# A change to a kernel

A Trainium2 kernel in raw Bass. Each change is traced through the code before it is run; then its result is given, and at the end why.

## The inputs

From the reference program:

~~~python
kernel_name = 'mk_vit_tower_cls_d1_tok_img256_r4_22a362'
~~~

The reference program's inputs, by name, type and shape:

~~~text
x: float32 [4, 64, 64, 64]
cls_tok: float32 [1, 1, 64]
L0_tok_conv1_w: float32 [16, 64]
L0_tok_conv1_b: float32 [16]
L0_tok_bn_gamma: float32 [16]
L0_tok_bn_beta: float32 [16]
L0_tok_bn_mean: float32 [16]
L0_tok_bn_var: float32 [16]
L0_tok_conv2_w: float32 [9, 16]
L0_tok_conv2_b: float32 [9]
L0_attn_fwd_log_real: float32 [64]
L0_attn_fwd_imag: float32 [64]
L0_attn_fwd_log_Delta: float32 [64]
L0_attn_fwd_B_real: float32 [64, 64]
L0_attn_fwd_B_imag: float32 [64, 64]
L0_attn_fwd_C_real: float32 [64, 64]
L0_attn_fwd_C_imag: float32 [64, 64]
L0_attn_fwd_D: float32 [64]
L0_attn_bwd_log_real: float32 [64]
L0_attn_bwd_imag: float32 [64]
L0_attn_bwd_log_Delta: float32 [64]
L0_attn_bwd_B_real: float32 [64, 64]
L0_attn_bwd_B_imag: float32 [64, 64]
L0_attn_bwd_C_real: float32 [64, 64]
L0_attn_bwd_C_imag: float32 [64, 64]
L0_attn_bwd_D: float32 [64]
L0_ffn_W1: float32 [64, 256]
L0_ffn_b1: float32 [256]
L0_ffn_Wg: float32 [256, 8]
L0_ffn_bg: float32 [8]
L0_ffn_Wd: float32 [8, 256, 64]
L0_ffn_bd: float32 [8, 64]
~~~

## The kernel

This version passes the check below. Parts that the changes do not touch are left out, as marked.

~~~python
import math
from contextlib import ExitStack
import numpy as np
import concourse.bass as bass
from concourse import mybir
ALU = mybir.AluOpType
ACT = mybir.ActivationFunctionType
AX = mybir.AxisListType
F32 = mybir.dt.float32
F32R = mybir.dt.float32r
B, C, HW = 4, 64, 64
CR, TAPS = 16, 9
F = HW
NS = 64
HID, EX = 256, 8
PAIRS = C * HW // 2
CH = 512
# ... lines 18 to 25 left out
class Tower:
    def __init__(self, nc, ctx, arrays, out):
# ... lines 28 to 32 left out
        def sb(name, shape, dt=F32):
            return ctx.enter_context(nc.sbuf_tensor(name, shape, dt))
# ... lines 35 to 49 left out
    def add_scan(self, nc, ctx):
        def sb(name, shape, dt=F32):
            return ctx.enter_context(nc.sbuf_tensor(name, shape, dt))
        self.uC = sb("uC", [128, B])
        self.decay = sb("decay", [128, 2])
        self.tab = sb("tab", [128, 2, 2, QUADS])
        self.LV = [sb(f"LV{n}", [128, 11, 128], F32R) for n in range(2)]
        self.N = [sb(f"N{n}", [128, 2, 2, 5, F], F32R) for n in range(2)]
        self.KI = [sb(f"KI{n}", [128, 2, 2, 2, F], F32R) for n in range(2)]
    def add_norm(self, nc, ctx):
        self.nc, self.at = nc, nc.sbuf_base
        ctx.enter_context(nc.sbuf_tensor("room", [128, 4 * PAIRS * 2], F32))
        self.u = [nc.alloc_sbuf_tensor_at(f"u{n}", [128, B, 2, QUADS], F32R, offset=self.at + 16 * PAIRS * n) for n in range(2)]
    def piece(self, name, value, b, first, shape, dt):
        return self.nc.alloc_sbuf_tensor_at(name, shape, dt, offset=self.at + 16 * PAIRS * value + 4 * PAIRS * b + 4 * first)
class Matrices:
    def __init__(self, nc, ctx):
        def sb(name, shape):
            return ctx.enter_context(nc.sbuf_tensor("m_" + name, shape, F32))
        self.ysc = sb("ysc", [3 * 2 * CR, 8])
        self.raw = sb("raw", [128, 4, 2])
        self.Bm = sb("Bm", [128, 2, 2, F])
        self.S = sb("S", [128, 40, 2])
        self.turn = sb("turn", [128, 10, 2, 2])
        self.M = sb("M", [128, 2, 2, 6, F])
        self.M0 = sb("M0", [128, 2, 2, F])
        self.by_re = sb("by_re", [128, 2, F])
# ... lines 77 to 82 stand in the diff
        def view(name, shape, dt):
            at[0] += 4 * math.prod(shape[1:])
            return nc.alloc_sbuf_tensor_at("m_" + name, shape, dt, offset=at[0] - 4 * math.prod(shape[1:]))
        self.img = view("img", [128, 2, PROW], F32)
        self.conv1L = view("conv1L", [128, 3, 2 * CR], F32)
        self.conv2L = view("conv2L", [YROWS, TAPS, 128], F32R)
        self.half = view("half", [128, 2, 2, QUADS // 2], F32)
class Rows:
    ITEMS = NCH + 1
    TPI = 2 * TILES
    NH = 6
    def __init__(self, nc, ctx, g):
        def sem(name):
            return ctx.enter_context(nc.semaphore("ex_" + name))
# ... lines 97 to 134 left out
    def rest(self, i, bank):
        P, n = self.rows(i), 128 * self.columns(i)
        self.nc.scalar.copy(self.hs[i % self.NH][0:P, 0:self.groups(i), :].rearrange("p t f -> p (t f)"),
                            bank[0:P, 0:n]).then_inc(self.rested, 1)
    def minus_sum(self, v, i):
# ... lines 140 to 143 left out
        self.nc.vector.tensor_reduce(self.stat[i % 2][0:P, 0, 0:T], self.hs[i % self.NH][0:P, 0:T, :], AX.X, ALU.add,
                                     negate=True).then_inc(self.summed, 1)
    def squares(self, act, i):
# ... lines 147 to 152 left out
        for t in range(self.groups(i)):
            last = self.nc.scalar.activation(self.xn[i % 3][0:P, t, :], self.hs[i % self.NH][0:P, t, :], ACT.Square, scale=float(F),
# ... lines 155 to 157 left out
    def factor(self, pool, i):
        gp, newton = self.nc.gpsimd, self.newton
# ... lines 160 to 164 left out
        gp.tensor_scalar(var, self.stat[i % 2][0:P, 1, 0:T], 1.0 / F ** 3, LN_EPS, ALU.mult, ALU.add).then_inc(newton, 1)
        pool.wait_ge(newton, 5 * i + 1)
        gp.tensor_tensor(guess, var, self.half[0:P, 0:T], ALU.pow).then_inc(newton, 1)
        pool.wait_ge(newton, 5 * i + 2)
        gp.tensor_tensor(corr, guess, guess, ALU.mult).then_inc(newton, 1)
        pool.wait_ge(newton, 5 * i + 3)
        gp.tensor_tensor(corr, corr, var, ALU.mult).then_inc(newton, 1)
        pool.wait_ge(newton, 5 * i + 4)
        gp.tensor_scalar(corr, corr, -0.5, 1.5, ALU.mult, ALU.add).then_inc(newton, 1)
        pool.wait_ge(newton, 5 * i + 5)
        gp.tensor_tensor(out, guess, corr, ALU.mult).then_inc(self.factored, 1)
    def normalise(self, act, i):
        act.wait_ge(self.factored, i + 1)
        P = self.rows(i)
        for t in range(self.groups(i)):
            last = self.nc.scalar.activation(self.xn[i % 3][0:P, t, :], self.hs[i % self.NH][0:P, t, :], ACT.Copy,
                                             scale=self.fac[i % 4][0:P, 3, t:t + 1])
# ... lines 182 to 190 left out
    def high(self, act, i, bank):
# ... lines 192 to 194 left out
        self.nc.scalar.copy(self.u[i % 2][0][:, 0:self.cols(i)], bank[:, 0:self.cols(i)]).then_inc(self.u_high, 1)
    def low(self, v, i, bank):
        v.wait_ge(self.u_high, i + 1)
        c = slice(0, self.cols(i))
        self.nc.vector.tensor_tensor(self.u[i % 2][1][:, c], bank[:, c], self.u[i % 2][0][:, c], ALU.subtract).then_inc(self.u_made, 1)
# ... lines 200 to 216 left out
    def part(self, v, i, h, par, low, whole, high):
        v.wait_ge(self.gelued, 4 * i + 2 * h + par + 1)
        self.nc.vector.tensor_tensor(low, whole, high, ALU.subtract).then_inc(self.parted, 1)
# ... lines 220 to 233 left out
def setup(nc, g, m):
    with ExitStack() as ctx:
        def sb(name, shape, dt=F32):
            return ctx.enter_context(nc.sbuf_tensor("s0_" + name, shape, dt))
        def ps(name, shape):
            return ctx.enter_context(nc.psum_tensor("p0_" + name, shape, F32))
        def sem(name):
            return ctx.enter_context(nc.semaphore("s0_" + name))
        rows = sb("rows", [8, 2, NS])
        Cin = sb("Cin", [F, 2, 3, NS])
        sgn = sb("sgn", [128, 1])
        w1o = sb("w1o", [CR, C])
        wk = sb("wk", [TAPS, CR + 1])
        w1d = sb("w1d", [CR, 2, C])
        wkd = sb("wkd", [TAPS, YROWS])
        bn5 = sb("bn5", [CR, 5])
        spread6 = sb("spread6", [CR, 6, CR])
        w2 = sb("w2", [YROWS, TAPS])
        w2p = sb("w2p", [YROWS, 2, TAPS], F32R)
        w2s = sb("w2s", [YROWS, TAPS])
        own = sb("own", [YROWS, 2])
        pC = ps("C", [128, 4, F])
        pS = ps("S", [128, 4, 2])
# ... lines 257 to 263 stand in the diff
        pool_const = sem("pool_const")
        dve = sem("dve")
# ... lines 266 to 272 stand in the diff
        with nc.Block() as block:
            vec = nc.vector
            steps = [0]
            def count(name):
                consts[name] = steps[0]
            @block.vector
            def _(v):
                def link(ins):
                    steps[0] += 1
                    ins.then_inc(dve, 1)
                    v.wait_ge(dve, steps[0])
                def tt(o, a, b, op):
                    link(vec.tensor_tensor(o, a, b, op))
                def ts(o, a, s1, s2, op0, op1=ALU.bypass):
                    link(vec.tensor_scalar(o, a, s1, s2, op0, op1) if s2 is not None
                         else vec.tensor_scalar(o, a, s1, None, op0))
                def stt(o, a, s, b, op0, op1):
                    link(vec.scalar_tensor_tensor(out=o, in0=a, scalar=s, in1=b, op0=op0, op1=op1))
                def copy(o, a):
                    link(vec.tensor_copy(o, a))
                def fill(o, c):
# ... lines 294 to 299 stand in the diff
                v.wait_ge(pool_const, 2)
                copy(spread6[:], g.ident[0:CR, 0:CR].unsqueeze(1).broadcast_to([CR, 6, CR]))
                link(vec.tensor_reduce(own[0:96], g.ident[0:96, 0:96].rearrange("p (r i o) -> p i r o", r=3, i=2),
                                       AX.XY, ALU.add))
                copy(g.center[:], g.ident[:])
                for h in range(2):
                    s = slice(64 * h, 64 * h + 64)
                    ts(g.center[s, s], g.ident[s, s], -1.0 / F, None, ALU.add)
                v.wait_ge(conv_in, 16 * 8)
                copy(w1d[:], w1o[:].unsqueeze(1).broadcast_to([CR, 2, C]))
                copy(wkd[:, 0:6 * CR].rearrange("k (r o) -> k r o", r=6), wk[:, 0:CR].unsqueeze(1).broadcast_to([TAPS, 6, CR]))
                copy(wkd[:, 6 * CR:], wk[:, CR:].broadcast_to([TAPS, 2]))
                count("conv_laid")
                v.wait_ge(ssm_in, 16 * 8)
                copy(rows[:, 1, :], rows[:, 0, :])
                count("ssm_laid")
                v.wait_ge(w_spread, 1)
                copy(m.ysc[:, 0:5], pN[:])
                cb, ga, be, mu, va = (m.ysc[:, n:n + 1] for n in range(5))
                ts(m.ysc[:, 5:6], va, BN_EPS, None, ALU.add)
                count("bnvar")
                copy(w2[:], pB[:])
                for b2 in range(2):
                    r = slice(C * b2, C * b2 + C)
                    copy(m.conv1L[r, :, CR * b2:CR * b2 + CR], pA[r, :].unsqueeze(1).broadcast_to([C, 3, CR]))
                copy(w2p[:, 0, :], w2[:])
                tt(w2p[:, 1, :], w2[:], w2p[:, 0, :], ALU.subtract)
                copy(w2s[:], w2p[:, 0, :])
                copy(w2s[32:64], w2p[32:64, 1, :])
                b2 = slice(3 * 2 * CR, YROWS)
                ts(w2s[b2], w2p[b2, 0, :], g.ident[b2, 96:97], None, ALU.mult)
                stt(w2s[b2], w2p[b2, 1, :], g.ident[b2, 97:98], w2s[b2], ALU.mult, ALU.add)
                for i in range(2):
                    ts(m.conv2L[:, :, C * i:C * i + C], w2s[:].unsqueeze(2).broadcast_to([YROWS, TAPS, C]),
                       own[:, i:i + 1], None, ALU.mult)
                v.wait_ge(sined, 1)
                link(vec.reciprocal(m.ysc[:, 7:8], m.ysc[:, 6:7]))
                tt(m.ysc[:, 6:7], ga, m.ysc[:, 7:8], ALU.mult)
                tt(m.ysc[:, 7:8], cb, mu, ALU.subtract)
                stt(m.ysc[:, 7:8], m.ysc[:, 7:8], m.ysc[:, 6:7], be, ALU.mult, ALU.add)
                s = lambda n: S[:, n, :]
                v.wait_ge(ssm_turned, 1)
                copy(raw[:], pS[:])
                count("raw")
                imag = raw[:, 1, :]
                v.wait_ge(exped, 2)
                stt(s(2), s(0), -1.0, s(1), ALU.mult, ALU.mult)
                count("ad")
                tt(s(3), imag, s(1), ALU.mult)
                magic = 1.5 * 2.0 ** 23
                ts(s(5), s(3), 1.0 / (2 * np.pi), magic, ALU.mult, ALU.add)
                ts(s(6), s(5), -magic, None, ALU.add)
                p1 = 6.28125
                p2 = float(np.float32(2 * np.pi - p1))
                p3 = float(2 * np.pi - p1 - p2)
                stt(s(7), s(6), -p1, s(3), ALU.mult, ALU.add)
                stt(s(7), s(6), -p2, s(7), ALU.mult, ALU.add)
                stt(s(7), s(6), -p3, s(7), ALU.mult, ALU.add)
                edge = float(np.nextafter(np.float32(np.pi), np.float32(0)))
                ts(s(7), s(7), edge, -edge, ALU.min, ALU.max)
                count("angle")
                ts(s(13), s(0), -1.0, None, ALU.mult)
                tt(s(14), s(13), s(13), ALU.mult)
                tt(s(15), imag, imag, ALU.mult)
# ... lines 364 to 394 stand in the diff
                    sp.dma_start(img[:, bp, HW:HW + HW * HW],
                                 g.x[2 * bp:2 * bp + 2].rearrange("b c h w -> (b c) (h w)")).then_inc(img_in, 16)
                sp.dma_start(w1o[:, :], g.conv1_w).then_inc(conv_in, 16)
                sp.dma_start(wk[:, 0:CR], g.conv2_w).then_inc(conv_in, 16)
                sp.dma_start(wk[:, CR:CR + 1], g.conv2_b.rearrange("(k a) -> k a", a=1)).then_inc(conv_in, 16)
                for n, v in enumerate((g.conv1_b, g.bn_gamma, g.bn_beta, g.bn_mean, g.bn_var)):
                    sp.dma_start(bn5[:, n:n + 1], v.rearrange("(p a) -> p a", a=1)).then_inc(conv_in, 16)
                image(0)
                for d, (_, _, _, _, _, Cr, Ci, _) in enumerate((g.ssm_f, g.ssm_b)):
# ... lines 404 to 410 stand in the diff
                pool.wait_ge(pool_const, 1)
                nc.gpsimd.affine_select(out=g.ident[:], in_=g.ident[:], compare_op=ALU.not_equal, fill=1.0,
                                        base=0, pattern=[[-1, 128]], channel_multiplier=1).then_inc(pool_const, 1)
                nc.gpsimd.iota(g.rank[:], pattern=[[-1, EX]], base=EX, channel_multiplier=0,
                               allow_small_or_imprecise_dtypes=True)
                nc.gpsimd.memset(g.hC[:], 0.0)
                nc.gpsimd.memset(g.bgc[:], 0.0)
                nc.gpsimd.memset(g.bd8[:], 0.0)
# ... lines 419 to 424 stand in the diff
                for n, at in enumerate((0, 1, 2, 7)):
                    for d in range(2):
                        act.dma_start(rows[2 * n + d:2 * n + d + 1, 0, :], dirs[d][at].rearrange("(a p) -> a p", a=1)).then_inc(ssm_in, 16)
                act.wait_ge(dve, consts["bnvar"])
                nc.scalar.activation(m.ysc[:, 6:7], m.ysc[:, 5:6], ACT.Sqrt).then_inc(sined, 1)
                act.wait_ge(dve, consts["raw"])
                nc.scalar.activation(S[:, 0, :], raw[:, 0, :], ACT.Exp).then_inc(exped, 1)
                nc.scalar.activation(S[:, 1, :], raw[:, 2, :], ACT.Exp).then_inc(exped, 1)
                act.wait_ge(dve, consts["ad"])
                nc.scalar.activation(S[:, 4, :], S[:, 2, :], ACT.Exp).then_inc(exped, 1)
# ... lines 435 to 440 stand in the diff
                pe.wait_ge(dve, consts["conv_laid"])
                nc.tensor.transpose(pA[:], w1d[:].rearrange("o b c -> o (b c)"), g.ident[0:CR, 0:CR])
                nc.tensor.transpose(pB[:], wkd[:], g.ident[0:TAPS, 0:TAPS])
                nc.tensor.matmul(pN[:], spread6[:].rearrange("o r p -> o (r p)"), bn5[:], start=True, stop=True).then_inc(w_spread, 1)
# ... lines 445 to 451 stand in the diff
                last.then_inc(c_turned, 1)
def slot_m(d, e):
    return 4 - e if d == FWD else e
def slot_n(d, k):
    return k if d == FWD else 4 - k
def state_matrices(nc, pool, g, m, sem):
    S, turn, M = m.S, m.turn, m.M
    step = sem("step")
    gp, steps = nc.gpsimd, [0]
    def link(ins):
        steps[0] += 1
        ins.then_inc(step, 1)
        pool.wait_ge(step, steps[0])
    def tt(o, a, b, op):
        link(gp.tensor_tensor(o, a, b, op))
    def ts(o, a, s1, s2=None, op0=ALU.mult, op1=ALU.bypass):
        link(gp.tensor_scalar(o, a, s1, s2, op0, op1) if s2 is not None else gp.tensor_scalar(o, a, s1, None, op0))
    def square(to, z):
        s = lambda n: S[:, n, :]
        gp.tensor_tensor(s(32), z[:, 0, :], z[:, 1, :], ALU.mult)
        tt(S[:, 30:32, :], z, z, ALU.mult)
        gp.tensor_tensor(s(33), s(30), s(31), ALU.subtract)
        gp.tensor_scalar(s(35), s(32), 2.0, None, ALU.mult)
        tt(s(34), s(30), s(31), ALU.add)
# ... lines 476 to 481 stand in the diff
    square(turn[:, 0], S[:, 22:24, :])
    for k in range(9):
        square(turn[:, k + 1], turn[:, k])
    link(gp.memset(g.tab[:, :, 0, 0:1], 1.0))
    link(gp.memset(g.tab[:, :, 1, 0:1], 0.0))
    for k in range(QUADS.bit_length() - 1):
        n = 2 ** k
        for d in range(2):
            t, half = g.tab[:, d, :, 0:n], [m.half[:, i, :, 0:n] for i in range(2)]
            gp.tensor_scalar(half[0], t, turn[:, k, 0, d:d + 1], None, ALU.mult)
            ts(half[1], t, turn[:, k, 1, d:d + 1])
            gp.tensor_tensor(g.tab[:, d, 0, n:2 * n], half[0][:, 0], half[1][:, 1], ALU.subtract)
            tt(g.tab[:, d, 1, n:2 * n], half[0][:, 1], half[1][:, 0], ALU.add)
    turned, kept = m.by_im, m.by_re
    def times(o, a, re, im, sign):
        gp.tensor_scalar(turned[:], a, im, None, ALU.mult)
        ts(kept[:], a, re)
        gp.tensor_tensor(o[:, 0], kept[:, 0], turned[:, 1], ALU.subtract if sign > 0 else ALU.add)
        tt(o[:, 1], kept[:, 1], turned[:, 0], ALU.add if sign > 0 else ALU.subtract)
    pool.wait_ge(m.b_in, 16 * 8)
    for d in range(2):
        ts(m.Bm[64:128, d, 1, :], m.Bm[64:128, d, 1, :], -1.0)
    for d in range(2):
        col = lambda n: S[:, n, d:d + 1]
# ... lines 506 to 509 left out
        gp.tensor_copy(m.M0[:, d], at(0)[:, 0:1].broadcast_to([128, 2, F]))
        at = lambda k: m.N[:, :, d, slot_n(d, k), :]
# ... lines 512 to 514 left out
def load_rest(sp, g, m):
    for d, (_, _, _, Br, Bi, _, _, _) in enumerate((g.ssm_f, g.ssm_b)):
        sp.dma_start(m.Bm[0:64, d, 0, :], Br).then_inc(m.b_in, 16)
        sp.dma_start(m.Bm[64:128, d, 0, :], Bi).then_inc(m.b_in, 16)
        sp.dma_start(m.Bm[0:64, d, 1, :], Bi).then_inc(m.b_in, 16)
        sp.dma_start(m.Bm[64:128, d, 1, :], Br).then_inc(m.b_in, 16)
    for par in range(2):
        sp.dma_start(g.W1d[F * par:F * par + F, :], g.W1).then_inc(m.ffn_in, 16)
    sp.dma_start(g.hC[0:F, 0:1], g.cls_tok.rearrange("a b f -> f (a b)")).then_inc(m.ffn_in, 16)
    sp.dma_start(g.b1c[:], g.b1.rearrange("(h p) -> p h", p=128), allow_slow_non_contiguous=True).then_inc(m.ffn_in, 16)
    sp.dma_start(g.WgT[:], g.Wg.rearrange("(h p) e -> p h e", p=128)).then_inc(m.ffn_in, 16)
    for h in range(2):
        sp.dma_start(g.WdT[:, h], g.Wd[:, 128 * h:128 * h + 128, :].rearrange("e p f -> p e f")).then_inc(m.ffn_in, 16)
    for par in range(2):
        sp.dma_start(g.bgc[2 * EX * par:2 * EX * par + EX, :], g.bg.rearrange("(e a) -> e a", a=1)).then_inc(m.ffn_in, 16)
    for t in range(4 * TILES):
        sp.dma_start(g.bd8[EX * t:EX * t + EX, t % (2 * TILES), :], g.bd).then_inc(m.ffn_in, 16)
    sp.wait_ge(m.ffn_in, 16 * FFN_LOADS)
# ... lines 533 to 536 left out
def involution(nc, g, m):
    CPI = HW * HW // CH
    ROWS = CH // HW
    NW = 3
    PART_AT = 5
    with ExitStack() as ctx:
        def sem(name):
            return ctx.enter_context(nc.semaphore("inv_" + name))
        prod = ctx.enter_context(nc.sbuf_tensor("inv_prod", [128, TAPS, ROWS, HW], F32))
        yf = ctx.enter_context(nc.sbuf_tensor("inv_yf", [3 * 2 * CR, CH], F32))
        ysb = [ctx.enter_context(nc.sbuf_tensor(f"inv_ysb{n}", [YROWS, CH], F32R)) for n in range(2)]
        pY = ctx.enter_context(nc.psum_tensor("inv_pY", [3 * 2 * CR, CH], F32))
        pW = [ctx.enter_context(nc.psum_tensor(f"inv_pW{n}", [128, ROWS, HW], F32)) for n in range(NW)]
        pS = ctx.enter_context(nc.psum_tensor("inv_pS", [128, CH], F32))
        reduced = sem("reduced")
        relued = sem("relued")
        parted = sem("parted")
        weighed = sem("weighed")
        filtered = sem("filtered")
        added = sem("added")
        moved = sem("moved")
        onesrow = sem("onesrow")
        def tap(k):
            dh, dw = k // 3 - 1, k % 3 - 1
            lo, hi = max(0, -dw), HW - max(0, dw)
# ... lines 562 to 567 stand in the diff
                body(bp, 2 * k + 1, 1, (bp, 2 * k + 2))
                body(bp, 2 * k + 2, 0, (bp, 2 * k + 3))
            body(bp, CPI - 1, 1, (1, 0) if bp == 0 else None)
        with nc.Block() as block:
            @block.tensor
# ... lines 573 to 578 stand in the diff
                def weigh(bp, hc, u, k):
                    n = bp * CPI + hc
                    if k == 0:
                        pe.wait_ge(parted, n + 1)
                    if k >= NW or not starts(bp, hc):
                        pe.wait_ge(filtered, n * TAPS + k - NW + 1)
                    nc.tensor.matmul(pW[k % NW][:], m.conv2L[:, k, :], ysb[u][:], start=True, stop=True).then_inc(weighed, 1)
                def body(bp, hc, u, following):
                    n = bp * CPI + hc
# ... lines 588 to 593 stand in the diff
                        for j in range(4):
                            last = nc.tensor.matmul(pS[:, 128 * j:128 * j + 128], prod[:, k, 2 * j:2 * j + 2, :], g.ident[:],
# ... lines 596 to 605 stand in the diff
                for bp in range(2):
                    chunks(pe, bp, body)
            @block.scalar
            def _(act):
                act.wait_ge(onesrow, 1)
                def relu(bp, hc, u):
                    n = bp * CPI + hc
                    act.wait_ge(reduced, n + 1)
                    if not starts(bp, hc):
                        act.wait_ge(parted, n)
                    nc.scalar.activation(yf[:], pY[:], ACT.Relu, bias=m.ysc[:, 7:8], scale=m.ysc[:, 6:7])
                    if bp > 0 or not (isinstance(hc, int) and hc < 2):
                        act.wait_ge(weighed, (n - 1) * TAPS)
                    nc.scalar.activation(ysb[u][0:3 * 2 * CR, :], pY[:], ACT.Relu, bias=m.ysc[:, 7:8],
                                         scale=m.ysc[:, 6:7]).then_inc(relued, 1)
                def body(bp, hc, u, following):
                    n = bp * CPI + hc
                    if following:
                        relu(*following, 1 - u)
                    act.wait_ge(added, (n + 1) * TAPS)
                    src = pS[:].rearrange("p (j r b c) -> p r b c j", j=2, r=2, b=2)
                    dst = g.hT[:].rearrange("p b r (c j) -> p r b c j", c=C)
                    for r in range(2):
                        last = nc.scalar.copy(dst[:, r, 2 * bp:2 * bp + 2, :, bass.ds(2 * hc, 2)], src[:, r])
# ... lines 630 to 634 left out
            def _(v):
                for k in range(TAPS):
                    _, dw, lo, hi = tap(k)
                    if dw:
                        edge = prod[:, k, :, 0:1] if dw < 0 else prod[:, k, :, HW - 1:HW]
                        nc.vector.memset(edge, 0.0)
                for n in range(2):
                    last = nc.vector.memset(ysb[n][3 * 2 * CR:YROWS, :].bitcast(F32), 1.0)
                last.then_inc(onesrow, 1)
                def part(bp, hc, u):
                    v.wait_ge(relued, bp * CPI + hc + 1)
                    low = slice(2 * 2 * CR, 3 * 2 * CR)
                    nc.vector.tensor_tensor(ysb[u][low], yf[low], ysb[u][low], ALU.subtract).then_inc(parted, 1)
                def body(bp, hc, u, following):
                    n = bp * CPI + hc
                    for k in range(TAPS):
# ... lines 651 to 656 stand in the diff
                        rows = m.img[:, bp, bass.ds(hc * CH + (1 + dh) * HW, CH)].rearrange("p (r w) -> p r w", w=HW)
                        nc.vector.tensor_tensor(prod[:, k, :, lo:hi], pW[k % NW][:, :, lo:hi],
                                                rows[:, :, lo + dw:hi + dw], ALU.mult).then_inc(filtered, 1)
                part(0, 0, 0)
                for bp in range(2):
                    chunks(v, bp, body)
            @block.gpsimd
            def _(pool):
                state_matrices(nc, pool, g, m, sem)
            @block.sync
            def _(sp):
                load_rest(sp, g, m)
def norm_and_matrices(nc, g, m):
    ITEMS = NCH + 1
    TPI = 2 * TILES
    NC, NU = 3, 2
    with ExitStack() as ctx:
        def sem(name):
            return ctx.enter_context(nc.semaphore("nm_" + name))
        def sb(name, shape, dt=F32):
            return ctx.enter_context(nc.sbuf_tensor("nm_" + name, shape, dt))
        def ps(name, shape):
            return ctx.enter_context(nc.psum_tensor("nm_p" + name, shape, F32))
# ... lines 680 to 682 left out
        pC = [ps(f"C{n}", [128, CH]) for n in range(NC)]
# ... lines 684 to 712 left out
        with nc.Block() as block:
            @block.tensor
            def _(pe):
                def turn_in(i):
                    if i >= NC:
                        pe.wait_ge(normed, i - NC + 1)
                    for j in range(columns(i)):
                        src = g.hC[:] if is_cls(i) else hflat[:, i * CH + 128 * j:i * CH + 128 * j + 128]
                        last = nc.tensor.matmul(pC[i % NC][0:rows(i), 128 * j:128 * j + 128], src, g.center[:],
# ... lines 722 to 744 left out
                for k in range(ITEMS + 2):
# ... lines 746 to 749 left out
                    if k == 1:
                        for d in range(2):
                            first = 0 if d == FWD else 1
                            ins = nc.tensor.matmul(pK[:, d, :, :], m.M0[:, d, :, :], m.N[:, 0, d, first:first + 4, :],
# ... lines 754 to 760 left out
            def _(act):
                def squares(i):
# ... lines 763 to 766 left out
                    nc.scalar.activation(sq[i % 2][0:P, 0:T, :].rearrange("p t f -> p (t f)"), pC[i % NC][0:P, 0:F * T],
# ... lines 768 to 774 left out
                def high(i):
                    act.wait_ge(turned, i + 1)
                    if is_cls(i):
                        nc.scalar.copy(g.uC[:], pU[i % NU][:, 0:B]).then_inc(high_made, 1)
                        return
                    if by_pool(i):
                        if i >= 4:
                            act.wait_ge(low_by_pool, low_count(i - 4))
                        nc.scalar.copy(whole[i // 2 % 2][:], pU[i % NU][:])
                    nc.scalar.copy(uflat[0][:, span(i)], pU[i % NU][:]).then_inc(high_made, 1)
                for k in range(ITEMS + 2):
# ... lines 786 to 791 left out
                    if k == 4:
                        nc.scalar.copy(g.N[0][:], m.N[:]).then_inc(highs, 1)
                    if k in (6, 8, 14):
# ... lines 795 to 797 left out
                        nc.scalar.copy(g.LV[0][:, 4 * n:4 * n + c, :], pT[n % 2][:, 0:c, :]).then_inc(highs, 1)
            @block.vector
            def _(v):
                def scale(i):
# ... lines 802 to 805 left out
                    nc.vector.tensor_tensor(xn[i % 2][0:P, 0:T, :], pC[i % NC][0:P, 0:F * T].rearrange("p (t f) -> p t f", f=F),
# ... lines 807 to 813 left out
                def total_up(i):
# ... lines 815 to 818 left out
                    nc.vector.tensor_reduce(total[i % 2][0:P, 0:T], sq[i % 2][0:P, 0:T, :], AX.X, ALU.add).then_inc(summed, 1)
                def low(i):
                    v.wait_ge(high_made, i + 1)
                    nc.vector.tensor_tensor(uflat[1][:, span(i)], pU[i % NU][:], uflat[0][:, span(i)], ALU.subtract).then_inc(low_made, 1)
# ... lines 823 to 827 left out
                def inputs_high(d):
# ... lines 829 to 831 left out
                    for r in (lo, hi):
                        last = nc.vector.scalar_tensor_tensor(out=K0[r, d, :], in0=g.ident[r, r], scalar=m.raw[r, 3, d:d + 1],
                                                              in1=power(d, 0)[r], op0=ALU.mult, op1=ALU.add)
# ... lines 835 to 839 left out
                def inputs_low(d):
                    v.wait_ge(step, 2 * d + 2)
                    for r, which, j, k in plans[d]:
                        nc.vector.tensor_tensor(g.KI[1][r, d, which, j, :], value(d, r, k), g.KI[0][r, d, which, j, :],
                                                ALU.subtract)
                def weights_low(n):
                    c = 4 if n < 2 else 3
                    v.wait_ge(highs, n + 2)
                    nc.vector.tensor_tensor(g.LV[1][:, 4 * n:4 * n + c, :], pT[n % 2][:, 0:c, :], g.LV[0][:, 4 * n:4 * n + c, :],
                                            ALU.subtract).then_inc(lv_parted, 1)
                for k in range(ITEMS + 2):
                    if there(k - 2):
                        scale(k - 2)
# ... lines 853 to 865 left out
            def _(pool):
                def variance(i):
# ... lines 868 to 871 left out
                    nc.gpsimd.tensor_scalar(var[i % 2][0:P, 0:T], total[i % 2][0:P, 0:T], 1.0 / F, LN_EPS, ALU.mult, ALU.add).then_inc(varied, 1)
                def refine(i):
# ... lines 874 to 880 left out
                    nc.gpsimd.tensor_scalar(c, c, -0.5, 1.5, ALU.mult, ALU.add).then_inc(newton, 1)
# ... lines 882 to 885 left out
                def low(i):
                    pool.wait_ge(high_made, i + 1)
                    nc.gpsimd.tensor_tensor(uflat[1][:, span(i)], whole[i // 2 % 2][:], uflat[0][:, span(i)],
                                            ALU.subtract).then_inc(low_by_pool, 1)
# ... lines 890 to 894 left out
                for k in range(ITEMS + 2):
# ... lines 896 to 900 left out
                    if k == 7:
                        pool.wait_ge(highs, 1)
                        nc.gpsimd.tensor_tensor(g.N[1][:], m.N[:], g.N[0][:], ALU.subtract)
def state_space(nc, g, m, f):
# ... lines 905 to 908 left out
    with ExitStack() as ctx:
        def sem(name):
            return ctx.enter_context(nc.semaphore("ssm_" + name))
        def sb(name, shape):
            return ctx.enter_context(nc.sbuf_tensor("ssm_" + name, shape, F32))
        pV = [[ctx.enter_context(nc.psum_tensor(f"ssm_v{n}{t}", [128, CH], F32)) for t in range(2)] for n in range(2)]
        pY = [ctx.enter_context(nc.psum_tensor(f"ssm_y{n}", [128, CH], F32)) for n in range(4)]
        rot = [sb(f"rot{n}", [128, 2, CH]) for n in range(2)]
        free = m.N[:].rearrange("p a b s f -> p (a b s f)")
        z = [free[:, CH * n:CH * n + CH] for n in range(2)]
        back = [sb(f"back{n}", [128, CH]) for n in range(2)]
        zP = [[ctx.enter_context(nc.sbuf_tensor(f"ssm_z{n}{t}", [128, 2, QUADS + 1], F32R)) for t in range(2)] for n in range(2)]
# ... lines 921 to 953 left out
        with nc.Block() as block:
            @block.tensor
            def _(pe):
# ... lines 957 to 979 left out
                def leave(b, s):
                    d, h = ORDER[s]
                    for q in range(2):
# ... lines 983 to 999 left out
                        for n in range(2):
                            for value, weight in PARTS:
                                last = nc.tensor.matmul(out, g.N[weight][:, n, d, first:first + 2, :], before(zP[n][value], d, h),
                                                        start=False, stop=(n == 1 and (value, weight) == PARTS[-1]))
                        last.then_inc(yielded, 1)
                def leave_class(b):
# ... lines 1006 to 1008 left out
                    for n in range(2):
                        for value in range(2):
                            last = whole(out, [w[:, n, BWD, 3, :] for w in g.N], zP[n][value][:, BWD, 0:1].bitcast(F32),
# ... lines 1012 to 1029 left out
                def batch(b, more):
                    for s in range(STEPS):
                        if s + 1 < STEPS:
                            enter(b, s + 1, not (b == 0 and s + 1 < 2))
                        elif more:
# ... lines 1035 to 1046 left out
            def _(v):
# ... lines 1048 to 1052 left out
                def step(b, s, n0):
# ... lines 1054 to 1061 left out
                    nc.vector.tensor_tensor(r[:, 0, :], r[:, 0, :], r[:, 1, :], ALU.add).then_inc(turned, 1)
                    if n == FIRST + 5:
                        v.wait_ge(f.w1_made, 2)
                        nc.vector.tensor_tensor(f.W1P[1][:], pV[(n - 1) % 2][1][:, 0:HID], f.W1P[0][:], ALU.subtract).then_inc(f.w1_parted, 1)
# ... lines 1066 to 1069 left out
                    nc.vector.tensor_tensor_scan(zz[:], g.decay[:, d:d + 1].broadcast_to([128, CH]), r[:, 0, :], initial,
                                                 ALU.mult, ALU.add).then_inc(scanned, 1)
# ... lines 1072 to 1078 left out
                    if n == FIRST + 5:
                        v.wait_ge(f.bd_high, 1)
                        half = slice(f.TPI * EX, 2 * f.TPI * EX)
                        nc.vector.tensor_tensor(f.bdP[half], g.bd8[half].rearrange("k t f -> k (t f)"), f.bdh[half], ALU.subtract).then_inc(f.bd_parted, 1)
                    v.wait_ge(highs, n + 1)
                    for t in range(2):
                        last = nc.vector.tensor_tensor(after(zP[t][1], d, h), back[t][:], after(zP[t][0], d, h), ALU.subtract)
                    last.then_inc(stated, 1)
                v.wait_ge(cls_g, 2)
                nc.vector.tensor_tensor(zP[0][1][:, FWD, 0:1], pY[0][:, 0:1], zP[0][0][:, FWD, 0:1], ALU.subtract).then_inc(start, 1)
# ... lines 1089 to 1097 left out
            def _(act):
                act.wait_ge(cls_y, 1)
                nc.scalar.copy(zP[0][0][:, FWD, 0:1], pY[0][:, 0:1]).then_inc(cls_g, 1)
                nc.scalar.activation(act_c[:, 0:1], pY[1][0:F, 0:1], ACT.Gelu).then_inc(cls_g, 1)
                def high(b, s):
                    act.wait_ge(backed, b * STEPS + s + 1)
                    for t in range(2):
                        last = nc.scalar.copy(after(zP[t][0], *ORDER[s]), back[t][:])
# ... lines 1106 to 1109 left out
                def rows_ahead(n):
# ... lines 1111 to 1116 left out
                    if k == 4:
                        act.wait_ge(f.w1_made, 1)
                        nc.scalar.copy(f.W1P[0][:], pV[n % 2][1][:, 0:HID]).then_inc(f.w1_made, 1)
                        f.normalise(act, 0)
                        half = slice(f.TPI * EX, 2 * f.TPI * EX)
                        nc.scalar.copy(f.bdh[half], g.bd8[half].rearrange("k t f -> k (t f)"))
                        nc.scalar.copy(f.bdP[0:f.TPI * EX], g.bd8[0:f.TPI * EX].rearrange("k t f -> k (t f)")).then_inc(f.bd_high, 1)
# ... lines 1124 to 1133 left out
                def batch(b, first, more):
                    for n in range(YPB):
# ... lines 1136 to 1139 left out
                        elif n == 2 * (STEPS - 1) and more:
# ... lines 1141 to 1157 left out
            def _(pool):
                pool.wait_ge(cls_g, 2)
                nc.gpsimd.tensor_tensor(g.hC[0:F, :], g.hC[0:F, :], act_c[:, 0:1].broadcast_to([F, B]), ALU.add).then_inc(cls_a, 1)
                pool.wait_ge(cls_a, 1)
                def rows_ahead(k):
                    if k == 0:
# ... lines 1164 to 1168 left out
                        for par in range(2):
                            for value in range(2):
                                nc.gpsimd.tensor_copy(f.WgP[:, value, par, :, 16 * par:16 * par + EX], g.WgT[:])
                            last = nc.gpsimd.tensor_tensor(f.WgP[:, 0, par, :, 16 * par + EX:16 * par + 2 * EX], g.WgT[:], f.Wgh[:],
                                                           ALU.subtract)
# ... lines 1174 to 1180 left out
                    if k == 6:
                        pool.wait_ge(f.wg_high, 2)
                        nc.gpsimd.tensor_tensor(f.WdP[1][:], g.WdT[:].rearrange("p h e f -> p h (e f)"), f.WdP[0][:], ALU.subtract).then_inc(f.wd_parted, 1)
                def batch(b):
                    for n in range(YPB):
# ... lines 1186 to 1188 left out
                        if n < YPB - 1:
# ... lines 1190 to 1193 left out
                            nc.gpsimd.tensor_tensor(t, t, act_y[n % 4][:], ALU.add).then_inc(summed, 1)
                        else:
                            c = g.hC[0:F, bass.ds(b, 1)]
                            nc.gpsimd.tensor_tensor(c, c, act_c[:, 1:2], ALU.add).then_inc(summed, 1)
                for b in range(B):
                    batch(b)
def experts(nc, g, f):
# ... lines 1201 to 1204 left out
    with ExitStack() as ctx:
        def sem(name):
            return ctx.enter_context(nc.semaphore("ex_" + name))
        def sb(name, shape, dt=F32):
            return ctx.enter_context(nc.sbuf_tensor("ex_" + name, shape, dt))
        def ps(name, shape):
            return ctx.enter_context(nc.psum_tensor("ex_p" + name, shape, F32))
# ... lines 1212 to 1237 left out
        consts = sem("consts")
# ... lines 1239 to 1254 left out
        with nc.Block() as block:
# ... lines 1256 to 1356 left out
            def _(act):
# ... lines 1358 to 1364 left out
                def keep_gate(i):
# ... lines 1366 to 1369 left out
                    nc.scalar.copy(gT[:, 0:P], pT[:, 0:P]).then_inc(gate_kept, 1)
# ... lines 1371 to 1376 left out
                def tanh(i):
                    act.wait_ge(dv, GATE * i + 3)
                    P, T = rows(i), groups(i)
                    nc.scalar.activation(gl[0:P, 2, 0:T], gl[0:P, 0, 0:T], ACT.Tanh, scale=0.5).then_inc(tanhed, 1)
# ... lines 1381 to 1406 left out
            def _(v):
# ... lines 1408 to 1421 left out
                def choose_best(i):
# ... lines 1423 to 1429 left out
                    nc.vector.tensor_reduce(G(3), logits, AX.X, ALU.add).then_inc(dv, 1)
# ... lines 1431 to 1433 left out
                    nc.vector.tensor_tensor(G(0), G(3), wide(s(0)), ALU.subtract).then_inc(dv, 1)
# ... lines 1435 to 1445 left out
                def weigh_best(i):
# ... lines 1447 to 1452 left out
                    nc.vector.tensor_scalar(G(4), G(2), -0.5, 0.5, ALU.mult, ALU.add).then_inc(dv, 1)
# ... lines 1454 to 1456 left out
                    nc.vector.tensor_reduce(s(2), inverse[0:P, 0:T, :], AX.X, ALU.add).then_inc(dv, 1)
# ... lines 1458 to 1467 left out
                def finish(i):
# ... lines 1469 to 1473 left out
                    nc.vector.tensor_tensor(res[i % 2][0:P, 0:T, :], bias[i % 2][0:P, 0:T, :], picked[i % 2][0:P, 0:T, :],
                                            ALU.add).then_inc(finished, 1)
# ... lines 1476 to 1513 left out
                nc.vector.memset(inverse[:, :, EX:], -float(EX)).then_inc(consts, 1)
                v.wait_ge(consts, 1)
# ... lines 1516 to 1522 left out
            def _(pool):
                def tree(i, k):
# ... lines 1525 to 1530 left out
                    nc.gpsimd.tensor_tensor(s4[0:P, 0:T], m[:, :, 0:4 * F], m[:, :, 4 * F:], ALU.add).then_inc(halved, 1)
                    pool.wait_ge(halved, b + 1)
                    nc.gpsimd.tensor_tensor(s2[0:P, 0:T], s4[0:P, 0:T, 0:2 * F], s4[0:P, 0:T, 2 * F:], ALU.add).then_inc(quartered, 1)
                    pool.wait_ge(quartered, b + 1)
                    nc.gpsimd.tensor_tensor(s1[0:P, 0:T], s2[0:P, 0:T, 0:F], s2[0:P, 0:T, F:], ALU.add).then_inc(eighthed, 1)
# ... lines 1536 to 1539 left out
                    nc.gpsimd.tensor_tensor(picked[i % 2][0:P, first:first + T], s1[0:P, 0:T], hs[i % NH][0:P, first:first + T],
                                            ALU.add).then_inc(reduced, 1)
# ... lines 1542 to 1549 left out
            def _(sp):
                rows_out = g.out[:, 1:, :].rearrange("b (h j p q r) c -> b q h p j (r c)", h=2, j=TILES, p=128, q=2, r=2)
                for i in range(NCH):
                    sp.wait_ge(finished, i + 1)
                    sp.dma_start(rows_out[i // 4, i % 4 // 2, i % 2],
                                 res[i % 2][:].rearrange("p (j r) c -> p j (r c)", r=2)).then_inc(stored[i % 2], 16)
                sp.wait_ge(finished, ITEMS)
                sp.dma_start(g.out[:, 0, :], res[NCH % 2][0:B, 0, :]).then_inc(cls_stored, 16)
                sp.wait_ge(cls_stored, 16)
                for n in range(2):
                    sp.wait_ge(stored[n], 16 * NCH // 2)
SSM_NAMES = ["log_real", "imag", "log_Delta", "B_real", "B_imag", "C_real", "C_imag", "D"]
# ... lines 1562 to 1579 left out
~~~

## The check

Each version is built for the chip and then run in the instruction-level simulator with its race detector on. The run must end, and the outputs must be finite and agree with the reference within bounds. A version can fail by a data race, a semaphore race, a deadlock, NaN or inf, wrong values, a read of memory that it has not written, or a refusal by the build. The simulator fills memory that was never written with NaN and refuses most reads of bytes that still belong to an earlier tile. The race detector takes semaphore waits and drains, with what follows from them, as order. Queue order serves between TensorE's matmuls and transposes, except in the row-tile case below; on another engine it does not order a compute instruction's write after an earlier compute instruction's read, whatever the distance. It also counts as data races, when nothing orders them, two engines on one PSUM bank and 32-partition quadrant, reads included; two matmuls from different row tiles of one tiling mode into one bank and quadrant; and two Pool instructions in which different Q7 cores both read or both write the same 16 partitions, the cores being counted from each operand's start partition. A wait on an engine's compute instruction covers its earlier compute instructions. Most reads of SBUF or PSUM bytes last written under another tensor's name are refused, padding included.

## Change 1, to the kernel above

~~~diff
--- before.py
+++ after.py
@@ -77,6 +77,7 @@
         self.by_im = sb("by_im", [128, 2, F])
         self.ffn_in = ctx.enter_context(nc.semaphore("ffn_in"))
         self.b_in = ctx.enter_context(nc.semaphore("b_in"))
+        self.img_in = ctx.enter_context(nc.semaphore("img_in"))
         self.N = sb("N", [128, 2, 2, 5, F])
     def add_pictures(self, nc, g):
         at = [g.at]
@@ -257,7 +258,7 @@
         pA = ps("A", [128, CR])
         pB = ps("B", [YROWS, TAPS])
         pN = ps("N", [3 * 2 * CR, 5])
-        img_in = sem("img_in")
+        img_in = m.img_in
         ssm_in = sem("ssm_in")
         c_in = sem("c_in")
         conv_in = sem("conv_in")
@@ -266,7 +267,7 @@
         exped = sem("exped")
         sined = sem("sined")
         ssm_turned = sem("ssm_turned")
-        c_turned = sem("c_turned")
+        c_turned, c_laid = sem("c_turned"), sem("c_laid")
         w_spread = sem("w_spread")
         consts = {}
         img, raw, S = m.img, m.raw, m.S
@@ -294,6 +295,7 @@
                     link(vec.memset(o, c))
                 fill(sgn[0:64], 1.0)
                 fill(sgn[64:128], -1.0)
+                count("sgn")
                 fill(m.M[:, :, :, 5, :], 0.0)
                 fill(m.conv1L[:], 0.0)
                 fill(own[:], 1.0)
@@ -364,31 +366,6 @@
                 tt(s(14), s(14), s(15), ALU.add)
                 ts(s(14), s(14), 1e-12, None, ALU.max)
                 link(vec.reciprocal(s(15), s(14)))
-                tt(s(16), s(13), s(15), ALU.mult)
-                stt(s(17), imag, -1.0, s(15), ALU.mult, ALU.mult)
-                v.wait_ge(c_in, 16 * 4)
-                for d in range(2):
-                    copy(Cin[:, d, 2, :], Cin[:, d, 0, :])
-                count("c_laid")
-                v.wait_ge(exped, 3)
-                v.wait_ge(sined, 3)
-                tt(s(10), s(9), s(9), ALU.mult)
-                ts(s(10), s(10), -2.0, 1.0, ALU.mult, ALU.add)
-                tt(s(11), s(4), s(10), ALU.mult)
-                tt(s(12), s(4), s(8), ALU.mult)
-                ts(s(18), s(11), -1.0, None, ALU.add)
-                tt(s(19), s(16), s(18), ALU.mult)
-                tt(s(20), s(17), s(12), ALU.mult)
-                tt(s(19), s(19), s(20), ALU.subtract)
-                tt(s(20), s(16), s(12), ALU.mult)
-                tt(s(21), s(17), s(18), ALU.mult)
-                tt(s(20), s(20), s(21), ALU.add)
-                tt(s(21), s(4), s(4), ALU.mult)
-                tt(g.decay[:], s(21), s(21), ALU.mult)
-                v.wait_ge(c_turned, 1)
-                for d in range(2):
-                    ts(m.N[:, 0, d, slot_n(d, 0), :], pC[:, 2 * d, :], sgn[:, 0:1], None, ALU.mult)
-                    ts(m.N[:, 1, d, slot_n(d, 0), :], pC[:, 2 * d + 1, :], -1.0, None, ALU.mult)
             @block.sync
             def _(sp):
                 def image(bp):
@@ -404,7 +381,7 @@
                     sp.dma_start(Cin[:, d, 0, :], Cr).then_inc(c_in, 16)
                     sp.dma_start(Cin[:, d, 1, :], Ci).then_inc(c_in, 16)
                 image(1)
-                sp.wait_ge(img_in, 32)
+                sp.wait_ge(img_in, 16)
             @block.gpsimd
             def _(pool):
                 nc.gpsimd.memset(g.ident[:], 0.0).then_inc(pool_const, 1)
@@ -419,6 +396,10 @@
                 for bp in range(2):
                     nc.gpsimd.memset(img[:, bp, 0:HW], 0.0)
                     nc.gpsimd.memset(img[:, bp, PROW - HW:PROW], 0.0)
+                pool.wait_ge(c_in, 16 * 4)
+                for d in range(2):
+                    last = nc.gpsimd.tensor_copy(Cin[:, d, 2, :], Cin[:, d, 0, :])
+                last.then_inc(c_laid, 1)
             @block.scalar
             def _(act):
                 dirs = (g.ssm_f, g.ssm_b)
@@ -435,6 +416,11 @@
                 act.wait_ge(dve, consts["angle"])
                 nc.scalar.activation(S[:, 8, :], S[:, 7, :], ACT.Sin).then_inc(sined, 1)
                 nc.scalar.activation(S[:, 9, :], S[:, 7, :], ACT.Sin, scale=0.5).then_inc(sined, 1)
+                act.wait_ge(c_turned, 1)
+                act.wait_ge(dve, consts["sgn"])
+                for d in range(2):
+                    nc.scalar.activation(m.N[:, 0, d, slot_n(d, 0), :], pC[:, 2 * d, :], ACT.Copy, scale=sgn[:, 0:1])
+                    nc.scalar.activation(m.N[:, 1, d, slot_n(d, 0), :], pC[:, 2 * d + 1, :], ACT.Copy, scale=-1.0)
             @block.tensor
             def _(pe):
                 pe.wait_ge(pool_const, 2)
@@ -445,7 +431,7 @@
                 pe.wait_ge(dve, consts["ssm_laid"])
                 nc.tensor.transpose(pS[:].rearrange("p n d -> p (n d)"), rows[:].rearrange("n r s -> n (r s)"),
                                     g.ident[0:8, 0:8]).then_inc(ssm_turned, 1)
-                pe.wait_ge(dve, consts["c_laid"])
+                pe.wait_ge(c_laid, 1)
                 for d in range(2):
                     nc.tensor.transpose(pC[:, 2 * d, :], Cin[:, d, 0:2, :], g.ident[0:F, 0:F])
                     last = nc.tensor.transpose(pC[:, 2 * d + 1, :], Cin[:, d, 1:3, :], g.ident[0:F, 0:F])
@@ -476,6 +462,24 @@
         ts(s(34), s(34), -1.0, 2.0, ALU.mult, ALU.add)
         gp.tensor_tensor(to[:, 0, :], s(33), s(34), ALU.mult)
         tt(to[:, 1, :], s(35), s(34), ALU.mult)
+    s = lambda n: S[:, n, :]
+    imag = m.raw[:, 1, :]
+    gp.tensor_tensor(s(16), s(13), s(15), ALU.mult)
+    gp.tensor_tensor(s(17), imag, s(15), ALU.mult)
+    tt(s(10), s(9), s(9), ALU.mult)
+    ts(s(17), s(17), -1.0)
+    ts(s(10), s(10), -2.0, 1.0, ALU.mult, ALU.add)
+    gp.tensor_tensor(s(12), s(4), s(8), ALU.mult)
+    tt(s(11), s(4), s(10), ALU.mult)
+    gp.tensor_tensor(s(20), s(17), s(12), ALU.mult)
+    ts(s(18), s(11), -1.0, None, ALU.add)
+    gp.tensor_tensor(s(21), s(17), s(18), ALU.mult)
+    tt(s(19), s(16), s(18), ALU.mult)
+    tt(s(19), s(19), s(20), ALU.subtract)
+    tt(s(20), s(16), s(12), ALU.mult)
+    tt(s(20), s(20), s(21), ALU.add)
+    tt(s(21), s(4), s(4), ALU.mult)
+    tt(g.decay[:], s(21), s(21), ALU.mult)
     ts(S[:, 36, :], S[:, 10, :], 1.0)
     ts(S[:, 37, :], S[:, 8, :], 1.0)
     square(S[:, 22:24, :], S[:, 36:38, :])
@@ -562,6 +566,8 @@
             return dh, dw, lo, hi
         def starts(bp, hc):
             return bp == 0 and isinstance(hc, int) and hc == 0
+        def starts_second(bp, hc):
+            return bp == 1 and isinstance(hc, int) and hc == 0
         def chunks(eng, bp, body):
             body(bp, 0, 0, (bp, 1))
             with eng.Fori(0, CPI // 2 - 1) as k:
@@ -573,6 +579,8 @@
             def _(pe):
                 def reduce(bp, hc):
                     n = bp * CPI + hc
+                    if starts_second(bp, hc):
+                        pe.wait_ge(m.img_in, 32)
                     pe.wait_ge(relued, n)
                     nc.tensor.matmul(pY[:], m.conv1L[:].rearrange("p r o -> p (r o)"),
                                      m.img[:, bp, bass.ds(HW + hc * CH, CH)], start=True, stop=True).then_inc(reduced, 1)
@@ -588,6 +596,10 @@
                     for k in range(TAPS):
                         if k == 0 and following:
                             reduce(*following)
+                        if k + NW < TAPS:
+                            weigh(bp, hc, u, k + NW)
+                        elif following:
+                            weigh(*following, 1 - u, k + NW - TAPS)
                         pe.wait_ge(filtered, n * TAPS + k + 1)
                         if k == 0:
                             pe.wait_ge(moved, n)
@@ -596,10 +608,6 @@
                                                     is_transpose=True, start=(k == 0 and j == 0),
                                                     stop=(k == TAPS - 1 and j == 3))
                         last.then_inc(added, 1)
-                        if k + NW < TAPS:
-                            weigh(bp, hc, u, k + NW)
-                        elif following:
-                            weigh(*following, 1 - u, k + NW - TAPS)
                 reduce(0, 0)
                 for k in range(NW):
                     weigh(0, 0, 0, k)
@@ -651,6 +659,8 @@
                         if k == PART_AT and following:
                             part(*following, 1 - u)
                         dh, dw, lo, hi = tap(k)
+                        if k == 0 and starts_second(bp, hc):
+                            v.wait_ge(m.img_in, 32)
                         v.wait_ge(weighed, n * TAPS + k + 1)
                         if not starts(bp, hc):
                             v.wait_ge(added, (n - 1) * TAPS + k + 1)
~~~

### Trace

1. The diff, hunk by hunk.
 - Matrices: gains semaphore `m.img_in`.
 - setup: `img_in` becomes an alias of `m.img_in`; `c_laid` becomes a semaphore.
 - Vector: `count("sgn")` added; 25 lines removed (S columns 10 to 12 and 16 to 21, `g.decay`, the Cin copies, the m.N writes).
 - Sync: the final wait drops from 32 to 16.
 - Pool: takes the Cin copies, increments `c_laid`.
 - Scalar: takes the four m.N writes from pC.
 - PE: waits on `c_laid`.
 - state_matrices: 16 Pool instructions on S and `g.decay`.
 - involution: `starts_second`, a wait of `m.img_in` at 32 on PE and on Vector, and `weigh` moved ahead of the transposes.

2. Names and build. `m.img_in` is entered in the same `ctx` as `b_in`, and setup already uses `m.img`, so m exists by then. `consts["sgn"]` is stored while the vector function is traced, ahead of the scalar one, as with `consts["bnvar"]`. Its value is 2: two fills, each linked, so both halves of sgn are complete at that count.

3. Pool Cin copies. `pool.wait_ge(c_in, 16 * 4)` is the full total of the four Cr/Ci DMAs, so all have landed. Each copy reads slot 0 and writes slot 2 on partitions 0 to 63, the same cores for both. `last.then_inc(c_laid, 1)` is on the second copy; a wait on it covers the first. PE waits `c_laid` 1 before reading `Cin[:, d, 1:3, :]`. The direct reads of slots 0 and 1 have the DMA order through Pool's wait. Closed.

4. Scalar m.N writes. `c_turned` 1 follows the last transpose, and TensorE completes in order, so all of pC is there. The operand is PSUM fp32, the destination SBUF, and `scale=sgn[:, 0:1]` is a [128,1] pointer, which the Trainium skill's ScalarE page allows on an ACTIVATE. The removed vector lines computed the same products. No increment follows; the readers are in the next Block. Setup already leaves Pool's `memset(img...)` with no increment for a reader in the next Block, so the Block's end has to carry that order. The same holds for S columns 4, 8 and 9, whose removed waits were `exped` 3 and `sined` 3.

5. Pool arithmetic in state_matrices. Each `tt`/`ts` waits for its own completion, which covers the unlinked ones before it.
 - s16, s17 unlinked, then linked s10: all three done before `ts(s(17), ...)`.
 - s12 unlinked, then linked s11, before s20 = s17·s12 reads s12.
 - s18 linked after s20; s21 unlinked, s19 linked.
 - s19 −= s20 linked before s20 is rewritten; s20 += s21 linked before s21 is rewritten.
 - s21 and decay linked.
 Every operand spans 128 partitions from 0. The inputs s13, s15, s4, s8, s9 and raw come from setup. The formula is the old one: −imag·s15, −2·s10+1, s11−1. None are PSUM operands, which Pool could not take. Values agree.

6. The moved `weigh`: can it deadlock? At tap k, `weigh(bp, hc, u, k + 3)` waits filtered ≥ 9n + (k+3) − 3 + 1 = 9n+k+1, the same number as the next line `pe.wait_ge(filtered, n * TAPS + k + 1)`. First chunk, k=0: filtered 1, met by Vector's product 0, whose weighed 1 comes from the prologue. Middle, k=5: weighs tap 8, after filtered 9n+6. At k=6 the next chunk's tap 0 waits parted n+2 and filtered 9(n+1)+0−3+1 = 9n+7. Vector does `part` for n+1 at its k=5, waiting relued n+2. Scalar issues that `relu` before `act.wait_ge(added, (n + 1) * TAPS)`, after reduced n+2, which PE made at k=0. So no wait there depends on the transposes of tap 6 of chunk n.
 Vector waits added (n−1)·9+k+1 from the previous chunk only, so delaying chunk n's transposes blocks nothing. Last tap, k=8 with no following: no `weigh`, then transposes. No cycle.
 pW[k % 3] is rewritten after the product that read it, exactly as before.

7. The second picture. `reduce(1, 0)` is called inside body(0, 7), with hc an integer 0, so `starts_second` holds and PE waits `m.img_in` 32. Vector's body(1, 0) also waits 32 at k=0. 32 is the total of both DMAs, so it is unambiguous. Later chunks with bp=1 follow on the same engines.

8. The first picture. `image(0)` runs before the Cin DMAs, `image(1)` after them. `def image(bp):` is followed directly by its one `dma_start(...).then_inc(img_in, 16)`, so there is no wait inside. Nothing between the two calls waits in the printed SP code. After both are issued, SP does `sp.wait_ge(img_in, 16)`. Which increments meet 16? Two DMAs are in flight on one semaphore, total 32. Is the first forced to be the one counted?

9. Testing that against the DMA rules. Both are issued from SP. The Trainium skill's DMA page says completion is not FIFO per issuing engine, and that two in-flight DMAs sharing one semaphore can pass a lower threshold before the earlier one has landed, since the later one's engine completions fill the count. Here 16 may be reached by part of image(0) plus part of image(1). Before the change the wait was 32, where both must have landed; the other visible setup thresholds, 16*8 and 16*4, are totals too. Could another line close it? `reduce(0, 0)` waits only `relued` 0 and reads `m.img[:, 0, ...]`; Vector's first products wait `weighed` only. Nothing waits for image(0) alone, and 32 is first waited for at the second picture. The Block's end drains engines, but that alone does not wait for the data of a DMA that SP issued. The wait meant to order image(0) before its readers is ambiguous.

10. How it would be met. The wait at 16 can be satisfied by either DMA's increments: a semaphore race at the end of setup, before any involution instruction reads img. A data race on `m.img[:, 0]`, if there is one, comes later. In simulated time image(0) is issued well earlier, so the values would probably be right; the detector is what would object.

11. Weighing. Steps 2 to 7 left no deadlock, illegal operand or unwritten read. The finding is the lowered wait of step 8. A pass stays possible if the detector treats DMAs of one SP queue as completing in order, which the DMA page does not support. The forecast is that a semaphore race on `img_in` is reported first, ahead of any data race on the first picture.

Verdict before the run: it fails with a semaphore race (chance of passing: 22 in 100).

### Result

The version failed with a semaphore race.

~~~text
SemaphoreRace: SP (I-262) waits for semaphore $123 img_in >= 16, which can be met by SP (I-196) (incremented it to 16) and also by SP (I-201) (incremented it to 32): on hardware the wait may pass after either.
~~~

## Trying a fix

Steps 8 to 10 found this fault. SP (I-262) waits for $123 img_in >= 16, which image(0) (likely I-196) or image(1) (likely I-201) can meet. Each picture needs its own semaphore, so 16 is one DMA's full count; both involution waits must follow the second.

~~~diff
--- before.py
+++ after.py
@@ -78,5 +78,5 @@
         self.ffn_in = ctx.enter_context(nc.semaphore("ffn_in"))
         self.b_in = ctx.enter_context(nc.semaphore("b_in"))
-        self.img_in = ctx.enter_context(nc.semaphore("img_in"))
+        self.img_in = [ctx.enter_context(nc.semaphore(f"img_in{n}")) for n in range(2)]
         self.N = sb("N", [128, 2, 2, 5, F])
     def add_pictures(self, nc, g):
@@ -371,5 +371,5 @@
                 def image(bp):
                     sp.dma_start(img[:, bp, HW:HW + HW * HW],
-                                 g.x[2 * bp:2 * bp + 2].rearrange("b c h w -> (b c) (h w)")).then_inc(img_in, 16)
+                                 g.x[2 * bp:2 * bp + 2].rearrange("b c h w -> (b c) (h w)")).then_inc(img_in[bp], 16)
                 sp.dma_start(w1o[:, :], g.conv1_w).then_inc(conv_in, 16)
                 sp.dma_start(wk[:, 0:CR], g.conv2_w).then_inc(conv_in, 16)
@@ -382,5 +382,5 @@
                     sp.dma_start(Cin[:, d, 1, :], Ci).then_inc(c_in, 16)
                 image(1)
-                sp.wait_ge(img_in, 16)
+                sp.wait_ge(img_in[0], 16)
             @block.gpsimd
             def _(pool):
@@ -581,5 +581,5 @@
                     n = bp * CPI + hc
                     if starts_second(bp, hc):
-                        pe.wait_ge(m.img_in, 32)
+                        pe.wait_ge(m.img_in[1], 16)
                     pe.wait_ge(relued, n)
                     nc.tensor.matmul(pY[:], m.conv1L[:].rearrange("p r o -> p (r o)"),
@@ -661,5 +661,5 @@
                         dh, dw, lo, hi = tap(k)
                         if k == 0 and starts_second(bp, hc):
-                            v.wait_ge(m.img_in, 32)
+                            v.wait_ge(m.img_in[1], 16)
                         v.wait_ge(weighed, n * TAPS + k + 1)
                         if not starts(bp, hc):
~~~

Each semaphore receives one increment of 16, so SP's wait at setup's end means the first picture has landed, and the PE and Vector waits mean the second has. The second picture still loads across the Block's end. One more semaphore stays allocated, which number 123 suggests is affordable. The remaining risk is a fault in the moved Pool, Scalar or PE work that the first report hid; the traced counts show none. Chance of passing: 87 in 100.

The patched version passed the check.

The pass confirms that one semaphore per picture removes the reported race, and no second fault showed; the patched version was not run on a chip. It cures the fault: 16 is now the whole count of each image DMA. Nothing of the change is given up, since the second picture may still land after setup's Block. It costs one more semaphore. The five edited lines were tested together, and the printed code shows no other place to mend.

## Why change 1 failed

The deciding rule is in the Trainium skill's DMA page: completion is not FIFO per issuing engine, and a threshold below the total of two in-flight DMAs can be filled partly by the later one. Before the change, the wait for 32, the total, protected the first picture.

On a chip too the wait may pass on a mixed count.

The trace in hindsight. Step 9 decided it: step 8 had asked whether the first image is forced to be the one counted, and step 9 answered from the DMA ordering rule. Both steps hold as to the wait itself. The message settles the doubt in step 11 about DMAs on one SP queue: for this wait the checker does not take image(0)'s and image(1)'s increments of `img_in` as ordered. The patched version's pass settles, for the checker, the Block-end order that step 4 inferred for the m.N writes and for S columns 4, 8 and 9, as well as the `weigh` order of step 6. A later data race on the first picture, which step 10 considered, is not in the message, which reports the semaphore race alone.

To carry over. When a wait on a semaphore shared by several in-flight DMAs is lowered below their total, check whether a later DMA's increments can also meet it; queue order does not exclude that. The lower wait is sound when each later increment is ordered after the wait or after the increments that it counts. Transfers that are to stay in flight together and be awaited separately, each by its own count, need a semaphore each.
